# A change to a kernel

A Trainium2 kernel in raw Bass. Each change is traced through the code before it is run; then its result is given, and at the end why.

## The inputs

From the reference program:

~~~python
kernel_name = 'mk_vit_tower_cls_d1_tok_img768_r4_82a4fe'
~~~

The reference program's inputs, by name, type and shape:

~~~text
x: float32 [128, 3, 64, 64]
cls_tok: float32 [1, 1, 192]
L0_tok_W: float32 [192, 768]
L0_tok_b: float32 [192]
L0_tok_pos: float32 [1, 16, 192]
L0_attn_w_qkv: float32 [576, 192]
L0_attn_w_proj: float32 [192, 192]
L0_attn_b_proj: float32 [192]
L0_ffn_f_know: float32 [128, 192, 128]
L0_ffn_r_know: float32 [128, 128, 192]
L0_ffn_W_fk: float32 [192, 64]
L0_ffn_b_fk: float32 [64]
L0_ffn_W_rk: float32 [192, 64]
L0_ffn_b_rk: float32 [64]
L0_ffn_emb_fk: float32 [128, 64]
L0_ffn_emb_rk: float32 [128, 64]
~~~

## The kernel

This version passes the check below. Parts that the changes do not touch are left out, as marked.

~~~python
import concourse.bass as bass
from concourse import mybir
from contextlib import ExitStack
B, NPOS, D = 128, 17, 192
IMGS = 7
P = IMGS * NPOS
NT = -(-B // IMGS)
KC = 6
HC = D // 2
NH, DH = 12, 16
NN, R, DS, K = 128, 128, 64, 4
BS = 64
NBLK = -(-(NT * P * K // BS + NN) // 8) * 8
ITS = NBLK // 8
ROWS = NBLK * BS
HI = ROWS // 128
MAXB = -(-NT * P // BS)
PARTS = NT - 3
FCOLS = NN * R // PARTS
CI, CM, CO, CU, CE, CB, CT, CP, CN, CG = 0, 128, 247, 375, 503, 505, 505 + NBLK, 505 + NBLK + MAXB, 506 + NBLK + MAXB, 634 + NBLK + MAXB
CR = CG + 96
NC = CR + NT
MAGIC = 1.5 * 2 ** 23
def constants(np):
    c = np.zeros((128, NC), np.float32)
    p = np.arange(128)
    c[:, CI:CI + 128] = np.eye(128)
    c[:, CM:CM + P] = (p[:, None] // NPOS) == (np.arange(P)[None] // NPOS)
    c[:, CO:CO + 128] = p[None]
    c[:, CU:CU + 128] = p[:, None] < p[None]
    c[:, CE] = (p // DH) % 2 == 0
    c[:, CE + 1] = (p // DH) % 2 == 1
    c[:, CB:CB + NBLK] = np.arange(NBLK)[None]
    c[:, CT:CT + MAXB] = BS * np.arange(MAXB)[None]
    c[:, CP] = ROWS + p
    c[:, CN:CN + 128] = p[:, None] <= p[None]
    c[:, CG:CG + 96] = (p[:, None] // DH) == (np.arange(96)[None] // DH)
    c[:, CR:CR + NT] = np.arange(NT)[None] * P + p[:, None]
    return c
def vit_block(nc, xt_d, wt_d, bias_d, wqkv_d, wproj_d, bproj_d, wmid_d, bmid_d, emb_d, f_d, r_d, const_d, out_d):
    f32, bf16, i32, u32 = mybir.dt.float32, mybir.dt.bfloat16, mybir.dt.int32, mybir.dt.uint32
    ALU, ACT, AX = mybir.AluOpType, mybir.ActivationFunctionType, mybir.AxisListType
    ds = bass.ds
    ctx = ExitStack()
    with ctx:
        def sb(name, shape, dt=f32):
            return ctx.enter_context(nc.sbuf_tensor(name, shape, dt))
        def ps(name):
            return ctx.enter_context(nc.psum_tensor(name, [128, 512], f32))
        def sem(name):
            return ctx.enter_context(nc.semaphore(name))
        x2_d = nc.dram_tensor("x2", [NT * P, D], f32, kind="Internal").ap()
        ys_d = nc.dram_tensor("ys", [ROWS, R], f32, kind="Internal").ap()
        h_d = nc.dram_tensor("h", [NT * P, R], f32, kind="Internal").ap()
        zs_d = nc.dram_tensor("zs", [ROWS, D], f32, kind="Internal").ap()
        W = sb("W", [128, NN * 2 * R])
        CST = sb("CST", [128, NC])
        H = sb("H", [P, NT, D])
        X2W = sb("X2W", [128, NT * D])
        X2 = X2W[0:P].rearrange("p (t d) -> p t d", d=D)
        XBT = X2W[:, 0:2048].rearrange("p (g c) -> p g c", g=4)
        M = sb("M", [P, NT, 2 * NN], bf16)
        MPRE = sb("MPRE", [P, NT + 1, 2 * NN], bf16)
        XBW = sb("XBW", [128, 8 * D])
        XB = XBW[:].rearrange("p (g a d) -> p g a d", g=4, a=2)
        HOT_HI = XBW[0:P, 0:8 * HI].rearrange("p (j k n) -> p j k n", j=2, k=K)
        TOPA = sb("TOPA", [P, NT, 2, K])
        IDXF = sb("IDXF", [P, NT, 2 * K])
        ZS = sb("ZS", [P, NT, 2])
        WTS = sb("WTS", [P, NT, 2, K])
        WSUM = sb("WSUM", [P, NT, 2])
        SLOT = sb("SLOT", [P, 2, NT, K])
        LOHI = sb("LOHI", [P, 2, 2, K])
        IDST = sb("IDST", [128, 2, K], i32)
        IDG = sb("IDG", [128, 4, 2], i32)
        TAB = sb("TAB", [128, 2, HI], i32)
        HSTG = sb("HSTG", [P, 2, R])
        G = sb("G", [128, 2, K, D])
        YB = [t[0:BS].rearrange("p (b d) -> p b d", d=D) for t in (G[:].rearrange("p j k d -> p (j k d)"), X2W[:, 2048:2048 + 8 * D])]
        JUNK = sb("JUNK", [P, K, NN], bf16)
        HOT_LO = [t[0:P, 0:2 * K * NN].rearrange("p (j k n) -> p j k n", j=2, k=K) for t in (G[:].rearrange("p j k d -> p (j k d)"), X2W)]
        SQ = sb("SQ", [P, K, NN])
        NB = sb("NB", [128, 2], bf16)
        NBF = sb("NBF", [128, 2])
        NBR = sb("NBR", [128, 2, 128], bf16)
        END = sb("END", [128, 2])
        GE = sb("GE", [128, 2, NBLK], bf16)
        ETF = sb("ETF", [1, 2, NBLK])
        ETAB = sb("ETAB", [1, 2, NBLK], i32)
        UB = sb("UB", [128, 128], bf16)
        UIB = sb("UIB", [128, 128], bf16)
        ONES = sb("ONES", [128, 128], bf16)
        THR = sb("THR", [128, MAXB])
        TICK = sb("TICK", [128, 5])
        used = [NN * R]
        def front(parts, shape, dt=f32):
            n = 1
# ... lines 98 to 109 left out
        XT = front(128, [2, KC, P])
        WT = front(128, [KC, D])
        WQKV = front(HC, [2, 3 * D])
        WPROJ = front(HC, [2, D])
        WMID = front(HC, [2, 2 * DS])
        BMID = front(128, [2])
        EMB = front(128, [2 * DS])
        ESQ = front(128, [2 * DS])
        ENS = front(128, [6, 2])
        EBD = front(128, [2 * NN])
        BIASE = front(P, [2, D])
        BPROJ = front(P, [D])
        LNC = front(P, [4])
        Y = front(P, [2, D])
        X2P = front(P, [2, D])
        YT = front(HC, [2, 2, P])
        QK = front(HC, [2, 4, P])
        Q = front(HC, [2, 2, 2, P])
        EX = front(HC, [4, P])
        RX = front(HC, [4, P])
        V32 = front(P, [2, NH, 2 * DH])
        KS = front(HC, [2, IMGS])
        QKS = front(HC, [2, P])
        SM = front(P, [3, 2, 2, P])
        RD = front(HC, [2, P])
        OT = front(HC, [2, 2, P])
        X2T = front(HC, [2, 2, P])
        MID = front(128, [2, P])
        L = front(P, [2, 2 * NN])
        EJ = front(P, [2, NN])
        ST = front(P, [2, 6])
        MV = front(P, [4, 2])
        RS = front(P, [4, 6])
        TOPP = front(P, [2, 2, 8])
        IDXP = front(P, [2, 2, 8], u32)
        IDXS = front(P, [2, 2 * K])
        NM = front(P, [2, 2])
        MP = front(P, [2, NN], bf16)
        ID = CST[:, CI:CI + 128]
        IMASK = CST[0:P, CM:CM + P]
        IOTA = CST[0:P, CO:CO + NN]
        PB = [ps(f"PB{i}") for i in range(8)]
        PE_PROJ, PE_E = PB[0][0:P, 0:D], PB[1][0:P, 0:D]
        PE_YT = PB[3][0:HC, 0:2 * P].rearrange("p (c t) -> p c t", c=2)
        PE_X2T = PB[3][0:HC, 2 * P:4 * P].rearrange("p (c t) -> p c t", c=2)
        PE_QK = PB[2][0:HC, 0:4 * P].rearrange("p (c t) -> p c t", c=4)
        PE_S = [PB[3 + r][0:P, 0:4 * P].rearrange("p (c e t) -> p c e t", c=2, e=2) for r in range(3)]
        PE_V = PB[6][0:P, 0:D]
        PE_O = PB[6][0:HC, 0:2 * P].rearrange("p (c t) -> p c t", c=2)
        PE_DEN = PB[0][0:HC, D:D + 2 * P].rearrange("p (c t) -> p c t", c=2)
        PE_L, PE_MID = PB[7][0:P, 0:2 * NN], PB[7][:, 2 * NN:2 * NN + P]
        names = """met1 met3 metf metr loaded consts_in misc_set eb_sq eb_sum eb_sqrt eb_n1 eb_n2 eb_n3 eb_n4 eb_n5 eb_norm eb_T eb_ready
            x_in0 x_in1 emb_done emb_evac st1 stats1 rs1a rs1b rs1c rs1d rs1e rs1f rstd1 y_ready yT_done yT_evac qk_done act_qk qk_ready
            v_done v_ready s_done s_masked o_done o_rec oT_ready den_done qmask_ready ks_ready qks_ready pick0 pick1 hb_ready proj_done h2_ready st2 stats2
            rs2a rs2b rs2c rs2d rs2e rs2f rstd2 x2_ready x2_kept x2T_done x2T_evac mid_done mid_evac log_done log_evac max_done idx_done
            topk_done idx_kept negmax z_done m_ready mpre_ready
            f_in f_in_upper r_in x2_stored cnt_done nb_cmp nb_ready nbr_ready base_done end_ready ge_ready etab_done etf_ready etab_ready
            w1 w2 w3 w4 w5 w6 weights_ready
            rank_done slot_ready sc1 sc2 sc3 hi_ready lohi_ready lo_sq hot_lo hot_hi hot_used tab_done tab_ready
            gidx_ready gath0 gath1 comb1 comb2 comb3 hstg_ready h_stored0 h_stored1
            g2idx_ready g2a0 g2a1 comb21 comb22 comb23 comb24 out_ready out_stored""".split()
        S = {n: sem(n) for n in names}
        class Stage:
            def __init__(self, n):
                self.idx_ready = sem(f"{n}_idx_ready")
                self.rows_in = [sem(f"{n}_rows_in{i}") for i in range(4)]
                self.rows_T, self.rows_T_evac = sem(f"{n}_rows_T"), sem(f"{n}_rows_T_evac")
                self.mm_done, self.mm_evac = sem(f"{n}_mm_done"), sem(f"{n}_mm_evac")
                self.stored = [sem(f"{n}_stored{i}") for i in range(2)]
        FEAT, REST = Stage("feat"), Stage("rest")
        block = ctx.enter_context(nc.Block())
        def need(eng, s, val):
            if not isinstance(val, int) or val > 0:
                eng.wait_ge(S[s] if isinstance(s, str) else s, val)
        def apart(eng):
            eng.wait_ge(S["consts_in"], 16)
        def tile_loop(eng, body, first, last, head, tail):
            assert (last + 1 - tail - first - head) % 2 == 0 and (first + head) % 2 == 0
            for i in range(first, first + head):
                body(i, i % 2)
            with eng.Fori(0, (last + 1 - tail - first - head) // 2) as u:
                body(u * 2 + (first + head), 0)
                body(u * 2 + (first + head + 1), 1)
            for i in range(last + 1 - tail, last + 1):
                body(i, i % 2)
        def front_loop(eng, body):
            tile_loop(eng, body, 0, NT + 4, 6, 6)
        def on(i, s):
            return not isinstance(i, int) or 0 <= i - s < NT
        def pair_sem(i, j):
            return 8 * (i - j) + 16
        @block.sync
        def _(sp):
            sp.dma_start(CST[:], const_d).then_inc(S["consts_in"], 16)
            for dst, src in ((WT, wt_d), (BIASE, bias_d), (WQKV, wqkv_d), (EMB, emb_d),
                             (BMID[:, 0:1], bmid_d), (WPROJ, wproj_d), (BPROJ, bproj_d), (WMID, wmid_d)):
                sp.dma_start(dst, src).then_inc(S["loaded"], 16)
            def load_x(i, j):
                need(sp, "emb_done", i - 1)
                sp.dma_start(XT[:, j], xt_d[ds(i, 1)].rearrange("a p c t -> (a p) c t")).then_inc(S[f"x_in{j}"], 16)
                if not isinstance(i, int):
                    part = i - 2
                    sp.dma_start(W[0:HC, ds(part * FCOLS, FCOLS)], f_d[:, ds(part * FCOLS, FCOLS)]).then_inc(S["f_in"], 16)
            tile_loop(sp, load_x, 0, NT - 1, 2, 1)
            sp.wait_ge(S["x2_kept"], NT)
            sp.dma_start(x2_d.rearrange("(t p) d -> p t d", p=P), X2).then_inc(S["x2_stored"], 16)
            sp.wait_ge(S["m_ready"], 2 * NT)
            sp.wait_ge(S["z_done"], NT)
            sp.wait_ge(S["x2_kept"], NT)
            sp.wait_ge(S["idx_kept"], NT)
            sp.wait_ge(S["negmax"], NT)
            for q in (2, 3):
                sp.dma_start(W[0:HC, q * 8192:(q + 1) * 8192], f_d[:, q * 8192:(q + 1) * 8192]).then_inc(S["f_in_upper"], 16)
            def experts(st, dst, n):
                def step(i, j):
                    need(sp, st.mm_evac, 2 * i + 2)
                    sp.dma_start(dst[ds(i * 8 * BS, 8 * BS)].rearrange("(b p) d -> p b d", p=BS),
                                 YB[j][:, :, 0:n]).then_inc(st.stored[j], 16)
                tile_loop(sp, step, 0, ITS - 1, 2, 2)
            experts(FEAT, ys_d, R)
            sp.wait_ge(FEAT.mm_done, 2 * ITS)
            for q in range(4):
                sp.dma_start(W[:, q * 6144:(q + 1) * 6144], r_d[:, q * 6144:(q + 1) * 6144]).then_inc(S["r_in"], 16)
            def store_h(i, j):
                need(sp, "hstg_ready", i + 1)
                sp.dma_start(h_d[ds(i * P, P)], HSTG[:, j]).then_inc(S[f"h_stored{j}"], 16)
            tile_loop(sp, store_h, 0, NT - 1, 2, 1)
            experts(REST, zs_d, D)
            def store(i, j):
                need(sp, "out_ready", i + 1)
                sp.dma_start(out_d[ds(i, 1)].rearrange("a t d -> (a t) d"),
                             H[:, ds(i, 1)].rearrange("p a d -> p (a d)")).then_inc(S["out_stored"], 16)
            tile_loop(sp, store, 0, NT - 1, 2, 1)
            sp.wait_ge(S["out_stored"], 16 * NT)
        @block.tensor
        def _(pe):
# ... lines 246 to 248 left out
            pe.wait_ge(S["eb_norm"], 1)
            tr(PB[7][:, 0:128], ESQ, ID).then_inc(S["eb_T"], 1)
            def step(i, j):
                a, b, c, d, e, ja, jb, jc, jd, je = i - 1, i - 2, i - 3, i - 4, i - 5, 1 - j, j, 1 - j, j, 1 - j
# ... lines 253 to 311 left out
                if on(i, 4):
                    need(pe, "mid_evac", d + 1)
                    if isinstance(d, int) and d == 0:
                        pe.wait_ge(S["eb_ready"], 1)
                    mm(PE_L, MID[:, jd], EBD, start=True, stop=True).then_inc(S["log_done"], 1)
                if on(i, 2):
                    need(pe, "v_ready", a + 1 if on(i, 1) else b + 1)
                    if not on(i, 1):
                        need(pe, "oT_ready", b)
                    for r in range(3):
                        need(pe, "s_masked", 3 * b + r + 1)
                        for cc in range(2):
                            for odd in range(2):
                                last = mm(PE_O[32 * r:32 * r + 32, cc], V32[:, jb, 6 * cc + 2 * r + odd], SM[:, r, cc, odd],
                                          start=(odd == 0), stop=(odd == 1))
                    last.then_inc(S["o_done"], 1)
            front_loop(pe, step)
            pe.wait_ge(S["mpre_ready"], NT)
            pe.wait_ge(S["misc_set"], 1)
            for q in range(2):
                last = mm(PB[0][:, q:q + 1], MPRE[:, NT, q * NN:(q + 1) * NN], ONES[0:P, 0:1], start=True, stop=True)
            last.then_inc(S["cnt_done"], 1)
            pe.wait_ge(S["nbr_ready"], 1)
            mm(PB[0][:, 2:4], UIB[:], NB[:], start=True, stop=True).then_inc(S["base_done"], 1)
            pe.wait_ge(S["ge_ready"], 1)
            for q in range(2):
                last = mm(PB[6 + q][0:1, 0:NBLK], ONES[:, 0:1], GE[:, q], start=True, stop=True)
            last.then_inc(S["etab_done"], 1)
            def rank(q, i, j):
                need(pe, "slot_ready", i - 1 + q * NT)
                o = PB[2 + j][0:P, 0:NN]
                mm(o, NBR[:, q, 0:P], UB[:], start=True, stop=False)
                mm(o, UB[0:P, 0:P], M[:, ds(i, 1), q * NN:(q + 1) * NN].rearrange("p a n -> p (a n)"), start=False, stop=False)
                mm(o, ONES[0:P, 0:P], MPRE[:, ds(i, 1), q * NN:(q + 1) * NN].rearrange("p a n -> p (a n)"),
                   start=False, stop=True).then_inc(S["rank_done"], 1)
            def table(q, i, j):
                need(pe, "hot_lo", i + 1 + q * NT)
                need(pe, "hot_hi", i + 1 + q * NT)
                for k in range(K):
                    last = mm(PB[1][:, 0:HI], HOT_LO[q][:, j, k], HOT_HI[:, j, k], start=isinstance(i, int) and i + k == 0,
                              stop=isinstance(i, int) and i == NT - 1 and k == K - 1)
                last.then_inc(S["hot_used"], 1)
            def tables(q):
                rank(q, 0, 0)
                rank(q, 1, 1)
                def step(i, j):
                    table(q, i, j)
                    if not isinstance(i, int) or i + 2 < NT:
                        rank(q, i + 2, j)
                tile_loop(pe, step, 0, NT - 1, 2, 3)
            tables(0)
            def experts(st, q, na, m, n, wcol):
                def turn(i, j, h):
                    need(pe, st.rows_in[2 * j + h], 16 * (i - j) + 32)
                    need(pe, st.rows_T_evac, 2 * i + h - 3)
                    for a in range(2):
                        for cc in range(na):
                            t = a * na + cc
                            last = tr(PB[2 * j + h][0:m, t * 128:(t + 1) * 128], XB[:, 2 * j + h, a, cc * m:(cc + 1) * m], ID)
                    last.then_inc(st.rows_T, 1)
                def product(i, j, h):
                    _, e = nc.values_load_multi_w_load_instructions(ETAB[0:1, q, ds(i * 8 + 4 * h, 4)], engines=[mybir.EngineType.PE],
                                                                    min_val=0, max_val=(NN - 1) * wcol,
                                                                    skip_runtime_bounds_check_because="ETAB is clamped to the last neuron")
                    need(pe, st.rows_T_evac, 2 * i + h + 1)
                    need(pe, st.mm_evac, 2 * i + h - 1)
                    for b in range(4):
                        o = PB[4 + 2 * h + b // 2][0:BS, (b % 2) * n:(b % 2) * n + n]
                        for cc in range(na):
                            col = ((b // 2) * na + cc) * 128 + (b % 2) * BS
                            last = mm(o, XBT[0:m, 2 * j + h, col:col + BS], W[0:m, ds(e[b] + cc * n, n)], start=(cc == 0), stop=(cc == na - 1))
                    last.then_inc(st.mm_done, 1)
                turn(0, 0, 0)
                def step(i, j):
                    turn(i, j, 1)
                    product(i, j, 0)
                    if not isinstance(i, int) or i + 1 < ITS:
                        turn(i + 1, 1 - j, 0)
                    product(i, j, 1)
                tile_loop(pe, step, 0, ITS - 1, 2, 2)
            pe.wait_ge(S["etab_ready"], 1)
            pe.wait_ge(S["f_in"], 16 * PARTS)
            pe.wait_ge(S["f_in_upper"], 32)
            experts(FEAT, 0, 2, HC, R, 2 * R)
            tables(1)
            pe.wait_ge(S["r_in"], 64)
            experts(REST, 1, 1, 128, D, D)
        @block.scalar
        def _(act):
            A = nc.scalar.activation
# ... lines 402 to 405 left out
            def step(i, j):
                a, b, c, d, e, ja, jb, jc, jd, je = i - 1, i - 2, i - 3, i - 4, i - 5, 1 - j, j, 1 - j, j, 1 - j
                if on(i, 1):
                    need(act, "yT_done", a + 1)
                    need(act, "v_done", a - 1)
                    nc.scalar.copy(YT[:, ja], PE_YT).then_inc(S["yT_evac"], 1)
                if on(i, 5):
                    need(act, "negmax", e + 1)
                    need(act, "z_done", e)
                    for q in range(2):
                        last = A(EJ[:, q], L[:, je, q * NN:(q + 1) * NN], ACT.Exp, bias=NM[:, je, q:q + 1],
                                 accum_out=ZS[:, ds(e, 1), q:q + 1].rearrange("p a q -> p (a q)"))
                    last.then_inc(S["z_done"], 1)
                if on(i, 1):
                    need(act, "qk_done", a + 1)
                    need(act, "qk_ready", a)
                    A(EX, PE_QK, ACT.Exp)
                    A(RX, PE_QK, ACT.Relu).then_inc(S["act_qk"], 1)
                    need(act, "v_done", a + 1)
                    need(act, "o_done", a - 1)
                    if isinstance(a, int) and a == 0:
                        act.wait_ge(S["misc_set"], 1)
                    v32 = V32[:, ja].rearrange("p (h e) d -> p h e d", e=2)
                    v = PE_V.rearrange("p (h e d) -> p h e d", e=2, d=DH)
                    nc.scalar.copy(v32[:, :, 0, 0:DH], v[:, :, 0])
                    nc.scalar.copy(v32[:, :, 1, DH:2 * DH], v[:, :, 1]).then_inc(S["v_ready"], 1)
                if on(i, 4):
                    need(act, "x2T_done", d + 1)
                    need(act, "mid_done", d - 1)
                    nc.scalar.copy(X2T[:, jd], PE_X2T).then_inc(S["x2T_evac"], 1)
                if on(i, 1):
                    need(act, "qk_ready", a + 1)
                    need(act, "s_done", 3 * (a - 1))
                    for odd in range(2):
                        last = A(Q[:, ja, :, odd], QK[:, ja, 0:2], ACT.Copy, scale=CST[0:HC, CE + odd:CE + odd + 1])
                    last.then_inc(S["qmask_ready"], 1)
                if on(i, 4):
                    need(act, "mid_done", d + 1)
                    need(act, "log_done", d - 1)
                    A(MID[:, jd], PE_MID, ACT.Identity, bias=BMID[:, 0:1]).then_inc(S["mid_evac"], 1)
                    need(act, "log_done", d + 1)
                    need(act, "idx_done", d - 1)
                    nc.scalar.copy(L[:, jd], PE_L).then_inc(S["log_evac"], 1)
            front_loop(act, step)
            def tables(q):
                def step(i, j):
                    need(act, "lohi_ready", i + 1 + q * NT)
                    need(act, "hot_lo", i + q * NT)
                    for k in range(K):
                        last = A(SQ[:, k], IOTA, ACT.Square, bias=LOHI[:, j, 1, k:k + 1])
                    last.then_inc(S["lo_sq"], 1)
                    need(act, "lo_sq", i + 1 + q * NT)
                    need(act, "hot_used", i - 1 + q * NT)
                    A(HOT_LO[q][:, j], SQ[:], ACT.Relu, scale=-1.0, bias=1.0).then_inc(S["hot_lo"], 1)
                tile_loop(act, step, 0, NT - 1, 2, 3)
            tables(0)
            act.wait_ge(S["w1"], 1)
            A(WTS[:], WTS[:], ACT.Exp).then_inc(S["w2"], 1)
            def experts(st, q, m, w):
                def stage(i, j, h):
                    nc.scalar.copy(IDG[:, 2 * j + h], TAB[:, q, ds(i * 4 + 2 * h, 2)]).then_inc(st.idx_ready, 1)
                act.wait_ge(S["tab_ready"], q + 1)
                for g in range(4):
                    stage(g // 2, g // 2, g % 2)
                def step(i, j):
                    for h in range(2):
                        need(act, st.rows_T, 2 * i + h + 1)
                        if not isinstance(i, int) or i + 2 < ITS:
                            stage(i + 2, j, h)
                        need(act, st.mm_done, 2 * i + h - 3)
                        nc.scalar.copy(XBT[0:m, 2 * j + h, 0:w], PB[2 * j + h][0:m, 0:w]).then_inc(st.rows_T_evac, 1)
                tile_loop(act, step, 0, ITS - 1, 2, 2)
            experts(FEAT, 0, HC, 512)
            tables(1)
            experts(REST, 1, 128, 256)
        @block.vector
        def _(dve):
            V = nc.vector
# ... lines 484 to 498 left out
            V.tensor_tensor(BIASE[:, 0], BIASE[:, 0], BIASE[:, 1], ALU.add).then_inc(S["misc_set"], 1)
            V.tensor_tensor(ESQ, EMB, EMB, ALU.mult).then_inc(S["eb_sq"], 1)
            dve.wait_ge(S["eb_sq"], 1)
            V.tensor_reduce(ENS[:, 0], ESQ.rearrange("p (q d) -> p q d", q=2), axis=AX.X, op=ALU.add).then_inc(S["eb_sum"], 1)
# ... lines 503 to 506 left out
            dve.wait_ge(S["eb_n2"], 1)
            V.tensor_tensor(ENS[:, 3], ENS[:, 3], ENS[:, 0], ALU.mult).then_inc(S["eb_n3"], 1)
            dve.wait_ge(S["eb_n3"], 1)
            V.tensor_tensor(ENS[:, 3], ENS[:, 3], ENS[:, 1], ALU.add).then_inc(S["eb_n4"], 1)
            dve.wait_ge(S["eb_n4"], 1)
            V.tensor_scalar(ENS[:, 4], ENS[:, 3], 0.5, 1e-8, ALU.mult, ALU.add).then_inc(S["eb_n5"], 1)
            dve.wait_ge(S["eb_n5"], 1)
            V.reciprocal(ENS[:, 5], ENS[:, 4]).then_inc(S["eb_n5"], 1)
            dve.wait_ge(S["eb_n5"], 2)
            V.tensor_tensor(ESQ.rearrange("p (q d) -> p q d", q=2), EMB.rearrange("p (q d) -> p q d", q=2),
                            ENS[:, 5].rearrange("p (q o) -> p q o", o=1).broadcast_to([128, 2, DS]), ALU.mult).then_inc(S["eb_norm"], 1)
            dve.wait_ge(S["eb_T"], 1)
            V.tensor_copy(EBD[0:DS, 0:NN], PB[7][0:DS, 0:NN])
            V.tensor_copy(EBD[DS:128, NN:2 * NN], PB[7][DS:128, 0:NN]).then_inc(S["eb_ready"], 1)
            dve.wait_ge(S["misc_set"], 1)
            def row(buf, t):
                return buf[:, ds(t, 1)].rearrange("p a d -> p (a d)")
            def pick(e, je, k):
                for q in range(2):
                    m, at = MP[:, q], IDXS[:, je, q * K + k:q * K + k + 1]
                    if k == 0:
                        need(dve, "m_ready", 2 * e)
                        V.tensor_scalar(m, IOTA, at, None, ALU.is_equal).then_inc(S[f"pick{q}"], 1)
                    else:
                        need(dve, f"pick{q}", e * (K - 1) + k)
                        V.scalar_tensor_tensor(row(M, e)[:, q * NN:(q + 1) * NN] if k == K - 1 else m, IOTA, at, m,
                                               ALU.is_equal, ALU.add).then_inc(S[f"pick{q}" if k < K - 1 else "m_ready"], 1)
            def step(i, j):
                a, b, c, d, e, ja, jb, jc, jd, je = i - 1, i - 2, i - 3, i - 4, i - 5, 1 - j, j, 1 - j, j, 1 - j
                if on(i, 1):
                    need(dve, "rstd1", a + 1)
                    need(dve, "yT_done", a - 1)
                    V.tensor_scalar(Y[:, ja], row(H, a), MV[:, ja, 0:1], RS[:, ja, 5:6], ALU.subtract, ALU.mult).then_inc(S["y_ready"], 1)
                if on(i, 4):
                    need(dve, "rstd2", d + 1)
                    need(dve, "x2_kept", d - 1)
                    need(dve, "x2T_done", d - 1)
                    V.tensor_scalar(X2P[:, jd], row(H, d), MV[:, 2 + jd, 0:1], RS[:, 2 + jd, 5:6], ALU.subtract, ALU.mult).then_inc(S["x2_ready"], 1)
                if on(i, 5):
                    apart(dve)
# ... lines 547 to 557 left out
                if on(i, 5):
                    need(dve, "max_done", e + 1)
                    need(dve, "z_done", e - 1)
                    V.tensor_scalar(NM[:, je], TOPP[:, je, :, 0], -1.0, None, ALU.mult).then_inc(S["negmax"], 1)
                    for q in range(2):
                        last = V.max_index(IDXP[:, je, q], TOPP[:, je, q], L[:, je, q * NN:(q + 1) * NN])
# ... lines 564 to 582 left out
                if on(i, 1):
                    need(dve, "act_qk", a + 1)
                    need(dve, "s_done", 3 * (a - 1))
                    V.scalar_tensor_tensor(QK[:, ja], EX, 1.0, RX, ALU.min, ALU.add).then_inc(S["qk_ready"], 1)
                if on(i, 5):
                    need(dve, "topk_done", e + 1)
# ... lines 589 to 597 left out
                if on(i, 1):
                    need(dve, "ks_ready", a + 1)
                    need(dve, "den_done", a)
                    V.tensor_tensor(QKS.rearrange("p c (m t) -> p (c m) t", m=IMGS), QK[:, ja, 0:2].rearrange("p c (m t) -> p (c m) t", m=IMGS),
                                    KS.rearrange("p c (m o) -> p (c m) o", o=1).broadcast_to([HC, 2 * IMGS, NPOS]),
                                    ALU.mult).then_inc(S["qks_ready"], 1)
                if on(i, 0):
                    apart(dve)
# ... lines 606 to 615 left out
                def mask(r):
                    need(dve, "s_done", 3 * b + r + 1)
                    V.tensor_tensor(SM[:, r].rearrange("p c e t -> p (c e) t"), PE_S[r].rearrange("p c e t -> p (c e) t"),
                                    IMASK.rearrange("p (o t) -> p o t", o=1).broadcast_to([P, 4, P]), ALU.mult).then_inc(S["s_masked"], 1)
                if on(i, 2):
                    need(dve, "o_done", b)
# ... lines 622 to 625 left out
                if on(i, 2):
# ... lines 627 to 629 left out
                    need(dve, "proj_done", b - 1)
                    V.tensor_tensor(OT[:, jb], PE_O, RD, ALU.mult).then_inc(S["oT_ready"], 1)
            front_loop(dve, step)
            dve.wait_ge(S["cnt_done"], 1)
            for q in range(2):
                V.tensor_scalar(THR[:], CST[:, CT:CT + MAXB], PB[0][:, q:q + 1], 0.0, ALU.is_lt, ALU.add,
                                accum_out=NBF[:, q:q + 1]).then_inc(S["nb_cmp"], 1)
                dve.wait_ge(S["nb_cmp"], q + 1)
            V.tensor_copy(NB[:], NBF[:]).then_inc(S["nb_ready"], 1)
            for q in range(2):
                last = V.tensor_scalar(NBR[:, q], ONES[:], NBF[:, q:q + 1], float(BS), ALU.mult, ALU.mult)
            last.then_inc(S["nbr_ready"], 1)
            dve.wait_ge(S["base_done"], 1)
            V.tensor_copy(END[:], PB[0][:, 2:4]).then_inc(S["end_ready"], 1)
            dve.wait_ge(S["end_ready"], 1)
            for q in range(2):
                last = V.tensor_scalar(GE[:, q], CST[:, CB:CB + NBLK], END[:, q:q + 1], None, ALU.is_ge)
            last.then_inc(S["ge_ready"], 1)
            def slots(q, i, j):
                need(dve, "rank_done", i + 1 + q * NT)
                for k in range(K):
                    last = V.scalar_tensor_tensor(JUNK[:, k], IOTA, IDXF[:, ds(i, 1), q * K + k:q * K + k + 1].rearrange("p a k -> p (a k)"),
                                                  PB[2 + j][0:P, 0:NN], ALU.is_equal, ALU.mult,
                                                  accum_out=SLOT[:, q, ds(i, 1), k:k + 1].rearrange("p a k -> p (a k)"))
                last.then_inc(S["slot_ready"], 1)
            def split(q, i, j):
                n = i + 1 + q * NT
                at = SLOT[:, q, ds(i, 1)].rearrange("p a k -> p (a k)")
                hi, lo = LOHI[:, j, 0], LOHI[:, j, 1]
                need(dve, "slot_ready", n)
                need(dve, "lo_sq", n - 2)
                V.tensor_scalar(hi, at, 1 / 128, -63.5 / 128, ALU.mult, ALU.add).then_inc(S["sc1"], 1)
                need(dve, "sc1", n)
                V.tensor_scalar(hi, hi, MAGIC, None, ALU.add).then_inc(S["sc2"], 1)
                need(dve, "sc2", n)
                V.tensor_scalar(hi, hi, MAGIC, None, ALU.subtract).then_inc(S["hi_ready"], 1)
                need(dve, "hi_ready", n)
                V.scalar_tensor_tensor(lo, hi, 128.0, at, ALU.mult, ALU.subtract).then_inc(S["lohi_ready"], 1)
            def hot_hi(q, i, j):
                need(dve, "hot_used", i - 1 + q * NT)
                for k in range(K):
                    last = V.tensor_scalar(HOT_HI[:, j, k], CST[0:P, CB:CB + HI], LOHI[:, j, 0, k:k + 1], CST[0:P, ds(CR + i, 1)],
                                           ALU.is_equal, ALU.mult)
                last.then_inc(S["hot_hi"], 1)
            def table(q):
                dve.wait_ge(S["hot_used"], NT * (q + 1))
                V.tensor_copy(TAB[:, q], PB[1][:, 0:HI]).then_inc(S["tab_ready"], 1)
            def tables0(i, j):
                slots(0, i, j)
                split(0, i, j)
                hot_hi(0, i, j)
            tile_loop(dve, tables0, 0, NT - 1, 2, 3)
            table(0)
            dve.wait_ge(S["etab_done"], 1)
            for q in range(2):
                last = V.tensor_scalar(ETF[:, q], PB[6 + q][0:1, 0:NBLK], float(NN - 1), float((2 * R, D)[q]), ALU.min, ALU.mult)
            last.then_inc(S["etf_ready"], 1)
            dve.wait_ge(S["etf_ready"], 1)
            V.tensor_copy(ETAB[:], ETF[:]).then_inc(S["etab_ready"], 1)
            dve.wait_ge(S["z_done"], NT)
            V.tensor_tensor(WTS[:], TOPA[:], TOPA[:, :, :, 0:1].broadcast_to([P, NT, 2, K]), ALU.subtract).then_inc(S["w1"], 1)
            V.reciprocal(ZS[:], ZS[:]).then_inc(S["w3"], 1)
            dve.wait_ge(S["w2"], 1)
            dve.wait_ge(S["w3"], 1)
            def over_k(t):
                return t[:].rearrange("p t (q o) -> p t q o", o=1).broadcast_to([P, NT, 2, K])
            V.tensor_tensor(WTS[:], WTS[:], over_k(ZS), ALU.mult).then_inc(S["w4"], 1)
            dve.wait_ge(S["w4"], 1)
            V.tensor_reduce(WSUM[:], WTS[:], axis=AX.X, op=ALU.add).then_inc(S["w5"], 1)
# ... lines 699 to 702 left out
            dve.wait_ge(S["w6"], 1)
            V.tensor_tensor(WTS[:], WTS[:], over_k(WSUM), ALU.mult).then_inc(S["weights_ready"], 1)
            def experts(st, n):
                def step(i, j):
                    if not isinstance(i, int) or i >= 2:
                        dve.wait_ge(st.stored[j], 8 * (i - j))
                    for h in range(2):
                        need(dve, st.mm_done, 2 * i + h + 1)
                        for u in range(2):
                            last = V.tensor_copy(YB[j][:, 4 * h + 2 * u:4 * h + 2 * u + 2, 0:n],
                                                 PB[4 + 2 * h + u][0:BS, 0:2 * n].rearrange("p (b n) -> p b n", b=2))
                        last.then_inc(st.mm_evac, 1)
                tile_loop(dve, step, 0, ITS - 1, 2, 2)
            experts(FEAT, R)
            dve.wait_ge(S["weights_ready"], 1)
            def idx1(i, j):
                if not isinstance(i, int) or i >= 2:
                    dve.wait_ge(S[f"gath{j}"], 32 * (i - j))
                V.tensor_copy(IDST[0:P, j], SLOT[:, 0, ds(i, 1)].rearrange("p a k -> p (a k)")).then_inc(S["gidx_ready"], 1)
            def weight(i, q, k):
                return WTS[:, ds(i, 1), q, k:k + 1].rearrange("p a k -> p (a k)")
            def combine1(i, j):
                dve.wait_ge(S[f"gath{j}"], 32 * (i - j) + 64)
                if not isinstance(i, int) or i >= 2:
                    dve.wait_ge(S[f"h_stored{j}"], 8 * (i - j))
                g, h = G[0:P, j], HSTG[:, j]
                V.tensor_scalar(h, g[:, 0, 0:R], weight(i, 0, 0), None, ALU.mult).then_inc(S["comb1"], 1)
                need(dve, "comb1", i + 1)
                V.scalar_tensor_tensor(h, g[:, 1, 0:R], weight(i, 0, 1), h, ALU.mult, ALU.add).then_inc(S["comb2"], 1)
                need(dve, "comb2", i + 1)
                V.scalar_tensor_tensor(h, g[:, 2, 0:R], weight(i, 0, 2), h, ALU.mult, ALU.add).then_inc(S["comb3"], 1)
                need(dve, "comb3", i + 1)
                V.scalar_tensor_tensor(h, g[:, 3, 0:R], weight(i, 0, 3), h, ALU.mult, ALU.add).then_inc(S["hstg_ready"], 1)
            idx1(0, 0)
            idx1(1, 1)
            def middle(i, j):
                slots(1, i, j)
                split(1, i, j)
                hot_hi(1, i, j)
                combine1(i, j)
                if not isinstance(i, int) or i + 2 < NT:
                    idx1(i + 2, j)
            tile_loop(dve, middle, 0, NT - 1, 2, 3)
            table(1)
            experts(REST, D)
            def idx2(i, j):
                if not isinstance(i, int) or i >= 2:
                    dve.wait_ge(S[f"g2a{j}"], 32 * (i - j))
                V.tensor_copy(IDST[0:P, j], SLOT[:, 1, ds(i, 1)].rearrange("p a k -> p (a k)")).then_inc(S["g2idx_ready"], 1)
            def finish(i, j):
                dve.wait_ge(S[f"g2a{j}"], 32 * (i - j) + 64)
                for k in range(K):
                    last = V.scalar_tensor_tensor(row(H, i), G[0:P, j, k], weight(i, 1, k), row(H, i), ALU.mult, ALU.add)
                    if k < K - 1:
                        last.then_inc(S[f"comb2{k + 1}"], 1)
                        need(dve, f"comb2{k + 1}", i + 1)
                last.then_inc(S["out_ready"], 1)
                if not isinstance(i, int) or i + 2 < NT:
                    idx2(i + 2, j)
            idx2(0, 0)
# ... lines 763 to 765 left out
        def _(pool):
            GP = nc.gpsimd
            pool.wait_ge(S["consts_in"], 16)
            pool.wait_ge(S["misc_set"], 1)
            def rstd(m, r, s, t):
                def c(k):
                    return RS[:, r, k:k + 1]
                GP.tensor_tensor(c(0), MV[:, m, 1:2], LNC[:, 1:2], ALU.add).then_inc(S[s + "a"], 1)
                need(pool, s + "a", t + 1)
                GP.tensor_tensor(c(1), c(0), LNC[:, 0:1], ALU.pow).then_inc(S[s + "b"], 1)
                need(pool, s + "b", t + 1)
                GP.tensor_tensor(c(2), c(1), c(1), ALU.mult).then_inc(S[s + "c"], 1)
                need(pool, s + "c", t + 1)
                GP.tensor_tensor(c(3), c(2), c(0), ALU.mult).then_inc(S[s + "d"], 1)
                need(pool, s + "d", t + 1)
                GP.tensor_tensor(c(4), c(3), LNC[:, 0:1], ALU.mult).then_inc(S[s + "e"], 1)
                need(pool, s + "e", t + 1)
                GP.tensor_tensor(c(3), c(4), LNC[:, 2:3], ALU.add).then_inc(S[s + "f"], 1)
                need(pool, s + "f", t + 1)
                GP.tensor_tensor(c(5), c(3), c(1), ALU.mult).then_inc(S["rstd" + s[2]], 1)
            def step(i, j):
                a, b, c, d, e, ja, jb, jc, jd, je = i - 1, i - 2, i - 3, i - 4, i - 5, 1 - j, j, 1 - j, j, 1 - j
                if on(i, 4):
                    need(pool, "x2_ready", d + 1)
                    GP.tensor_copy(X2[:, ds(d, 1)].rearrange("p a d -> p (a d)"), X2P[:, jd]).then_inc(S["x2_kept"], 1)
                if on(i, 3):
                    need(pool, "stats2", c + 1)
                    need(pool, "x2_ready", c - 1)
                    rstd(2 + jc, 2 + jc, "rs2", c)
                if on(i, 5):
                    need(pool, "topk_done", e + 1)
                    GP.tensor_copy(IDXF[:, ds(e, 1)].rearrange("p a k -> p (a k)"), IDXS[:, je]).then_inc(S["idx_kept"], 1)
                if on(i, 2):
                    need(pool, "y_ready", b + 1)
                    h = H[:, ds(b, 1)].rearrange("p a d -> p (a d)")
                    GP.tensor_tensor(h, h, BPROJ, ALU.add).then_inc(S["hb_ready"], 1)
                if on(i, 0):
                    need(pool, "stats1", i + 1)
                    need(pool, "y_ready", i - 1)
                    rstd(j, j, "rs1", i)
                if on(i, 5):
                    need(pool, "m_ready", 2 * e + 2)
                    need(pool, "mpre_ready", e)
                    GP.tensor_tensor(MPRE[:, ds(e + 1, 1)].rearrange("p a n -> p (a n)"), MPRE[:, ds(e, 1)].rearrange("p a n -> p (a n)"),
                                     M[:, ds(e, 1)].rearrange("p a n -> p (a n)"), ALU.add).then_inc(S["mpre_ready"], 1)
            front_loop(pool, step)
            def meet(site, col, n):
                need(pool, f"met{site}", n)
                GP.tensor_tensor(TICK[:, col:col + 1], TICK[:, 4:5], TICK[:, 4:5], ALU.add).then_inc(S[f"met{site}"], 1)
            def off(ids, j, k):
                return bass.IndirectOffsetOnAxis(ap=ids[:, j, k:k + 1], axis=0)
            def experts(st, site, col, src, n):
                def step(i, j):
                    for h in range(2):
                        need(pool, st.idx_ready, 2 * i + h + 1)
                        need(pool, st.rows_T, 2 * i + h - 3)
                        meet(site, col, 2 * i + h)
                        for a in range(2):
                            pool.indirect_dma_start(out=XB[:, 2 * j + h, a, 0:n], out_offset=None, in_=src, in_offset=off(IDG, 2 * j + h, a),
                                                    bounds_check=NT * P - 1, oob_is_err=False).then_inc(st.rows_in[2 * j + h], 16)
                tile_loop(pool, step, 0, ITS - 1, 2, 2)
            pool.wait_ge(S["x2_stored"], 16)
            experts(FEAT, "f", 0, x2_d, D)
            pool.wait_ge(FEAT.stored[0], 16 * (ITS // 2))
            pool.wait_ge(FEAT.stored[1], 16 * (ITS // 2))
            def gather_y(i, j):
                need(pool, "gidx_ready", i + 1)
                need(pool, "hstg_ready", i - 1)
                meet(1, 1, i)
                for k in range(K):
                    pool.indirect_dma_start(out=G[:, j, k, 0:R], out_offset=None, in_=ys_d, in_offset=off(IDST, j, k),
                                            bounds_check=ROWS - 1, oob_is_err=False).then_inc(S[f"gath{j}"], 16)
            tile_loop(pool, gather_y, 0, NT - 1, 2, 1)
            pool.wait_ge(S["h_stored0"], 16 * ((NT + 1) // 2))
            pool.wait_ge(S["h_stored1"], 16 * (NT // 2))
# ... lines 841 to 843 left out
            def gather_z(i, j):
                need(pool, "g2idx_ready", i + 1)
                need(pool, "out_ready", i - 1)
                meet(3, 3, i)
                for k in range(K):
                    pool.indirect_dma_start(out=G[:, j, k], out_offset=None, in_=zs_d, in_offset=off(IDST, j, k),
                                            bounds_check=ROWS - 1, oob_is_err=False).then_inc(S[f"g2a{j}"], 16)
            tile_loop(pool, gather_z, 0, NT - 1, 2, 1)
def kernel(x, cls_tok, L0_tok_W, L0_tok_b, L0_tok_pos, L0_attn_w_qkv, L0_attn_w_proj, L0_attn_b_proj, L0_ffn_f_know,
# ... lines 853 to 862 left out
    def halves(w):
        return w.reshape(2, HC, -1).transpose(1, 0, 2)
    bias = np.zeros((IMGS, NPOS, 2, D), np.float32)
# ... lines 866 to 884 left out
    args = [nc.dram_tensor(k, v.shape, mybir.dt.from_np(v.dtype), kind="ExternalInput").ap() for k, v in arrays.items()]
    out = nc.dram_tensor("out", [NT, P, D], mybir.dt.float32, kind="ExternalOutput").ap()
# ... lines 887 to 890 left out
~~~

## The check

Each version is built for the chip and then run in the instruction-level simulator with its race detector on. The run must end, and the outputs must be finite and agree with the reference within bounds. A version can fail by a data race, a semaphore race, a deadlock, NaN or inf, wrong values, a read of memory that it has not written, or a refusal by the build. The simulator fills memory that was never written with NaN and refuses most reads of bytes that still belong to an earlier tile.

## Change 1, to the kernel above

~~~diff
--- before.py
+++ after.py
@@ -18,8 +18,8 @@
 PARTS = NT - 3
 FCOLS = NN * R // PARTS
 CI, CM, CO, CU, CE, CB, CT, CP, CN, CG = 0, 128, 247, 375, 503, 505, 505 + NBLK, 505 + NBLK + MAXB, 506 + NBLK + MAXB, 634 + NBLK + MAXB
-CR = CG + 96
-NC = CR + NT
+CR, CQ = CG + 96, CG + 96 + NT
+NC = CQ + NT
 MAGIC = 1.5 * 2 ** 23
 def constants(np):
     c = np.zeros((128, NC), np.float32)
@@ -36,6 +36,7 @@
     c[:, CN:CN + 128] = p[:, None] <= p[None]
     c[:, CG:CG + 96] = (p[:, None] // DH) == (np.arange(96)[None] // DH)
     c[:, CR:CR + NT] = np.arange(NT)[None] * P + p[:, None]
+    c[:, CQ:CQ + NT] = -c[:, CR:CR + NT]
     return c
 def vit_block(nc, xt_d, wt_d, bias_d, wqkv_d, wproj_d, bproj_d, wmid_d, bmid_d, emb_d, f_d, r_d, const_d, out_d):
     f32, bf16, i32, u32 = mybir.dt.float32, mybir.dt.bfloat16, mybir.dt.int32, mybir.dt.uint32
@@ -85,7 +86,6 @@
         NBR = sb("NBR", [128, 2, 128], bf16)
         END = sb("END", [128, 2])
         GE = sb("GE", [128, 2, NBLK], bf16)
-        ETF = sb("ETF", [1, 2, NBLK])
         ETAB = sb("ETAB", [1, 2, NBLK], i32)
         UB = sb("UB", [128, 128], bf16)
         UIB = sb("UIB", [128, 128], bf16)
@@ -163,7 +163,7 @@
             v_done v_ready s_done s_masked o_done o_rec oT_ready den_done qmask_ready ks_ready qks_ready pick0 pick1 hb_ready proj_done h2_ready st2 stats2
             rs2a rs2b rs2c rs2d rs2e rs2f rstd2 x2_ready x2_kept x2T_done x2T_evac mid_done mid_evac log_done log_evac max_done idx_done
             topk_done idx_kept negmax z_done m_ready mpre_ready
-            f_in f_in_upper r_in x2_stored cnt_done nb_cmp nb_ready nbr_ready base_done end_ready ge_ready etab_done etf_ready etab_ready
+            f_in f_in_upper r_in x2_stored cnt_done nb_cmp nb_ready nbr_ready base_done end_ready ge_ready etab_done etab_ready
             w1 w2 w3 w4 w5 w6 weights_ready
             rank_done slot_ready sc1 sc2 sc3 hi_ready lohi_ready lo_sq hot_lo hot_hi hot_used tab_done tab_ready
             gidx_ready gath0 gath1 comb1 comb2 comb3 hstg_ready h_stored0 h_stored1
@@ -198,6 +198,11 @@
             return not isinstance(i, int) or 0 <= i - s < NT
         def pair_sem(i, j):
             return 8 * (i - j) + 16
+        def hot_hi(eng, ns, q, i, j):
+            need(eng, "lohi_ready", i + 1 + q * NT)
+            need(eng, "hot_used", i - 1 + q * NT)
+            ns.tensor_tensor(HOT_HI[:, j], CST[0:P, CB:CB + HI].rearrange("p (o n) -> p o n", o=1).broadcast_to([P, K, HI]),
+                             LOHI[:, j, 0].rearrange("p (k o) -> p k o", o=1).broadcast_to([P, K, HI]), ALU.is_equal).then_inc(S["hot_hi"], 1)
         @block.sync
         def _(sp):
             sp.dma_start(CST[:], const_d).then_inc(S["consts_in"], 16)
@@ -335,7 +340,7 @@
             mm(PB[0][:, 2:4], UIB[:], NB[:], start=True, stop=True).then_inc(S["base_done"], 1)
             pe.wait_ge(S["ge_ready"], 1)
             for q in range(2):
-                last = mm(PB[6 + q][0:1, 0:NBLK], ONES[:, 0:1], GE[:, q], start=True, stop=True)
+                last = mm(PB[6 + q][0:1, 0:NBLK], UB[:, NN - 1:NN], GE[:, q], start=True, stop=True)
             last.then_inc(S["etab_done"], 1)
             def rank(q, i, j):
                 need(pe, "slot_ready", i - 1 + q * NT)
@@ -447,6 +452,10 @@
                     need(act, "idx_done", d - 1)
                     nc.scalar.copy(L[:, jd], PE_L).then_inc(S["log_evac"], 1)
             front_loop(act, step)
+            act.wait_ge(S["etab_done"], 1)
+            for q in range(2):
+                last = A(ETAB[:, q], PB[6 + q][0:1, 0:NBLK], ACT.Copy, scale=float((2 * R, D)[q]))
+            last.then_inc(S["etab_ready"], 1)
             def tables(q):
                 def step(i, j):
                     need(act, "lohi_ready", i + 1 + q * NT)
@@ -456,7 +465,7 @@
                     last.then_inc(S["lo_sq"], 1)
                     need(act, "lo_sq", i + 1 + q * NT)
                     need(act, "hot_used", i - 1 + q * NT)
-                    A(HOT_LO[q][:, j], SQ[:], ACT.Relu, scale=-1.0, bias=1.0).then_inc(S["hot_lo"], 1)
+                    A(HOT_LO[q][:, j], SQ[:], ACT.Relu, scale=CST[0:P, ds(CQ + i, 1)], bias=CST[0:P, ds(CR + i, 1)]).then_inc(S["hot_lo"], 1)
                 tile_loop(act, step, 0, NT - 1, 2, 3)
             tables(0)
             act.wait_ge(S["w1"], 1)
@@ -658,6 +667,7 @@
                 hi, lo = LOHI[:, j, 0], LOHI[:, j, 1]
                 need(dve, "slot_ready", n)
                 need(dve, "lo_sq", n - 2)
+                need(dve, "hot_hi", n - 2)
                 V.tensor_scalar(hi, at, 1 / 128, -63.5 / 128, ALU.mult, ALU.add).then_inc(S["sc1"], 1)
                 need(dve, "sc1", n)
                 V.tensor_scalar(hi, hi, MAGIC, None, ALU.add).then_inc(S["sc2"], 1)
@@ -665,27 +675,16 @@
                 V.tensor_scalar(hi, hi, MAGIC, None, ALU.subtract).then_inc(S["hi_ready"], 1)
                 need(dve, "hi_ready", n)
                 V.scalar_tensor_tensor(lo, hi, 128.0, at, ALU.mult, ALU.subtract).then_inc(S["lohi_ready"], 1)
-            def hot_hi(q, i, j):
-                need(dve, "hot_used", i - 1 + q * NT)
-                for k in range(K):
-                    last = V.tensor_scalar(HOT_HI[:, j, k], CST[0:P, CB:CB + HI], LOHI[:, j, 0, k:k + 1], CST[0:P, ds(CR + i, 1)],
-                                           ALU.is_equal, ALU.mult)
-                last.then_inc(S["hot_hi"], 1)
             def table(q):
                 dve.wait_ge(S["hot_used"], NT * (q + 1))
                 V.tensor_copy(TAB[:, q], PB[1][:, 0:HI]).then_inc(S["tab_ready"], 1)
             def tables0(i, j):
-                slots(0, i, j)
+                if not isinstance(i, int) or i + 1 < NT:
+                    slots(0, i + 1, 1 - j)
                 split(0, i, j)
-                hot_hi(0, i, j)
+            slots(0, 0, 0)
             tile_loop(dve, tables0, 0, NT - 1, 2, 3)
             table(0)
-            dve.wait_ge(S["etab_done"], 1)
-            for q in range(2):
-                last = V.tensor_scalar(ETF[:, q], PB[6 + q][0:1, 0:NBLK], float(NN - 1), float((2 * R, D)[q]), ALU.min, ALU.mult)
-            last.then_inc(S["etf_ready"], 1)
-            dve.wait_ge(S["etf_ready"], 1)
-            V.tensor_copy(ETAB[:], ETF[:]).then_inc(S["etab_ready"], 1)
             dve.wait_ge(S["z_done"], NT)
             V.tensor_tensor(WTS[:], TOPA[:], TOPA[:, :, :, 0:1].broadcast_to([P, NT, 2, K]), ALU.subtract).then_inc(S["w1"], 1)
             V.reciprocal(ZS[:], ZS[:]).then_inc(S["w3"], 1)
@@ -735,13 +734,15 @@
                 V.scalar_tensor_tensor(h, g[:, 3, 0:R], weight(i, 0, 3), h, ALU.mult, ALU.add).then_inc(S["hstg_ready"], 1)
             idx1(0, 0)
             idx1(1, 1)
+            slots(1, 0, 0)
             def middle(i, j):
-                slots(1, i, j)
-                split(1, i, j)
-                hot_hi(1, i, j)
+                if not isinstance(i, int) or i + 1 < NT:
+                    slots(1, i + 1, 1 - j)
                 combine1(i, j)
                 if not isinstance(i, int) or i + 2 < NT:
                     idx1(i + 2, j)
+                split(1, i, j)
+                hot_hi(dve, V, 1, i, j)
             tile_loop(dve, middle, 0, NT - 1, 2, 3)
             table(1)
             experts(REST, D)
@@ -824,6 +825,7 @@
                             pool.indirect_dma_start(out=XB[:, 2 * j + h, a, 0:n], out_offset=None, in_=src, in_offset=off(IDG, 2 * j + h, a),
                                                     bounds_check=NT * P - 1, oob_is_err=False).then_inc(st.rows_in[2 * j + h], 16)
                 tile_loop(pool, step, 0, ITS - 1, 2, 2)
+            tile_loop(pool, lambda i, j: hot_hi(pool, GP, 0, i, j), 0, NT - 1, 2, 3)
             pool.wait_ge(S["x2_stored"], 16)
             experts(FEAT, "f", 0, x2_d, D)
             pool.wait_ge(FEAT.stored[0], 16 * (ITS // 2))
~~~

### Trace

1. The hunks in order.
 - Constants: `CR, CQ = CG + 96, CG + 96 + NT`, `NC = CQ + NT`; the CQ columns hold `-c[:, CR:CR + NT]`.
 - `ETF` and `etf_ready` are removed.
 - A shared `hot_hi(eng, ns, q, i, j)` is one `tensor_tensor` over [P, K, HI], touching HOT_HI, LOHI, `lohi_ready`, `hot_used`, `hot_hi`.
 - PE: the etab matmul's stationary operand becomes `UB[:, NN - 1:NN]` (PB[6], PB[7]).
 - ACT: writes ETAB from PB[6]/PB[7] and increments `etab_ready`; HOT_LO gets pointer scale and bias.
 - DVE: `split` gains `need(dve, "hot_hi", n - 2)`; the old `hot_hi` and the ETF block go; `slots` runs one tile ahead in `tables0` and `middle`, with JUNK, SLOT, PB[2], PB[3].
 - Pool: a `tile_loop` of `hot_hi` with q=0 before `experts(FEAT, ...)`.

2. Numbers. NT=19, P=119, NBLK=272, ITS=34, HI=136, CG=942, CR=1038, CQ=1057, NC=1076. CST grows by 19 floats per partition (76 bytes) and ETF returns 2176 bytes, so space does not grow.

3. Token values. Before, HOT_HI carried the token and HOT_LO was 0 or 1. Now HOT_LO is Relu(t - t*SQ), with t = 119*i + p. SQ=0 gives t; SQ≥1 gives at most 0, so 0. HOT_HI is 0 or 1. The product in PB[1] is the same, and token 0 gives 0 either way. HOT_LO is a view of the f32 tensors G and X2W, so t up to 2260 is exact. Scale and bias are [P, 1] operands, which the Trainium skill's ScalarE page allows per partition. CST is already read by ACT as IOTA.

4. ETAB value. Is the removed minimum of 127 replaced? The copy into UB is in left-out lines, but its uses in `rank` (exclusive prefix) match CU, p < column. Column 127 is 1 for p=0..126 and 0 for p=127. END is nondecreasing, so the count over the first 127 neurons equals min(count over 128, 127). The products are whole numbers up to 127*256=32512, exact in fp32 and int32. The value agrees.

5. ETAB order. PE increments `etab_done`; ACT executes `act.wait_ge(S["etab_done"], 1)`, reads banks 6 and 7, and increments `etab_ready` on the second copy. PE executes `pe.wait_ge(S["etab_ready"], 1)` before FEAT products write banks 4 to 7. Meanwhile `rank` uses PB[2]/PB[3] and `table` PB[1]. No bank is shared. ACT reaches this block right after `front_loop`, and PE's path to `etab_done` does not need ACT's table stage, so there is no cycle.

6. HOT_HI on Pool, q=0. All operands are SBUF and start at partition 0: CST broadcast over K, LOHI broadcast over HI, output f32 [119, 4, 136]. Extents agree. The loop has 2 head tiles, 14 in Fori (i=2..15) and 3 tail tiles, and 14 is even. At i=0 the waits are `lohi_ready`≥1 and none for `hot_used`; at i=2, ≥3 and ≥1; at i=18, ≥19 and ≥17. PE's table(i-2) has read slot j by then. The Trainium skill does not say whether GPSIMD accepts `is_equal`; it is an elementwise comparison.

7. Are LOHI slots overwritten too early? Split(i) now waits `hot_hi` ≥ i-1, which covers hot_hi(i-2) on the same j, and `lo_sq` ≥ i-1 covers ACT. For q=1, i=2 it waits for 20 and DVE has issued 21. This holds.

8. Can two producers of `hot_hi` mix? Pool makes increments 1..19. DVE's q=1 increments come after `table(0)` waits `hot_used`≥19, which PE reaches only after `hot_hi`≥19. PE's first q=1 wait is for 20. The counts are separated.

9. XBW: Pool's HOT_HI writes against its later gathers into XB. The chain hot_hi, `hot_used`, `tab_ready`, `idx_ready` stands before the first gather, so this reuse is ordered.

10. Deadlock from running ahead? PE issues rank 0 and rank 1, then table(0) and rank(2). DVE runs slots(0), slots(1), split(0). Split(0) lets ACT and Pool feed table(0), then rank(2) (needs `slot_ready`≥1) releases slots(2). Middle, i=7: slots(8) needs rank(8), issued after table(6), which needs split(6), done in the previous step. Last, i=18: slots is skipped. For q=1, `combine1` needs gathers fed by `idx1`, issued two ahead. It advances.

11. PSUM banks: slots(i+1) passes 1-j, the parity rank(i+1) used. Rank(i+2) writes bank 2+j after `slot_ready`≥i+1, which covers slots(i). No conflict there.

12. JUNK. Every `slots` call writes `JUNK[:, k]` for k=0..3, with no index on i or j. Before, split(i) followed slots(i) and waited `slot_ready` ≥ n, so slots(i+1) started after the earlier writes had completed. Does the new order keep that? In steady state split(i-1) stands between slots(i) and slots(i+1). Its waits on `sc1`, `sc2` and `hi_ready` are for DVE instructions issued behind slots(i). The Trainium skill calls the VectorE queue strict FIFO, and the kernel's `last.then_inc` idiom relies on a later completion covering earlier ones. Steady state holds.

13. The first pair, q=0: `slots(0, 0, 0)`, then tables0(0,0) immediately calls `slots(0, 1, 1)`. The only wait between them is `rank_done`≥2. Rank(1) on PE needs `slot_ready` ≥ 0, which `need` drops. Both ranks can be finished before slots(0) begins. So nothing waits for slots(0)'s JUNK[:, k] writes before slots(1) writes the same bytes. The same holds at `slots(1, 0, 0)` and `slots(1, 1, 1)`: `rank_done`≥21, and rank(1,1) needs only `slot_ready`≥19, met in the first pass.

14. Does a write after write on one engine count? The Trainium skill's VectorE page says the per-op DRAIN is a start-to-start gap, not a data-visibility fence, and asks for a semaphore for same-engine read-after-write; it does not state the write-after-write case. The printed code gives strong signs. JUNK has K slices although nothing printed reads it. ACT waits `need(act, "z_done", e)` on its own semaphore before rewriting the scratch EJ, and `meet` waits on `met` before rewriting TICK. Those waits serve only an overwrite by the same engine. The pair in step 13 lacks one.

15. Weighing. Values, ETAB, HOT_HI, LOHI, banks and progress all close. What remains is the unordered overwrite of JUNK between the first two `slots` calls of each pass, present on every schedule; the q=0 pair is met first. JUNK's contents are never used, so values would stay right, and only a detector that exempts same-engine overwrites would let it through. Small doubts remain over Pool `is_equal`. The forecast is a data race on JUNK in the first pass.

Verdict before the run: it fails with a data race (chance of passing: 22 in 100).

### Result

The version was refused by the build.

~~~text
AssertionError: tensor_tensor on nc.gpsimd: is_equal with in0 dt.float32, in1 dt.float32 and out dt.float32 has no Pool-engine datapath: with a floating-point out the Pool engine runs only pow, or add, subtract and mult on floating-point inputs (neuron-cc: NCC_IBIR766 "the Pool engine only supports pow/add/subtract/mult for float TensorTensor", or NCC_IXCG966 / NCC_IXCG083 when in0 is a 32- or 64-bit integer); use nc.vector.tensor_tensor
  line 828, in _: tile_loop(pool, lambda i, j: hot_hi(pool, GP, 0, i, j), 0, NT - 1, 2, 3)
  line 189, in tile_loop: body(i, i % 2)
  line 828, in <lambda>: tile_loop(pool, lambda i, j: hot_hi(pool, GP, 0, i, j), 0, NT - 1, 2, 3)
  line 204, in hot_hi: ns.tensor_tensor(HOT_HI[:, j], CST[0:P, CB:CB + HI].rearrange("p (o n) -> p o n", o=1).broadcast_to([P, K, HI]),
~~~

## Trying a fix

The build refuses `ns.tensor_tensor(..., ALU.is_equal)` when `ns` is `GP`: in a `tensor_tensor` with a floating-point output the Pool engine runs only pow, add, subtract and mult, and here in0, in1 and out are all float32. The added `tile_loop(pool, lambda i, j: hot_hi(pool, GP, 0, i, j), ...)` brings this about; the q=1 call uses `V`. Step 6 raised the question but let it stand. A repair can produce the q=0 comparisons on an engine that has them in this form. The Vector engine does, and the shared helper can follow `split(0, i, j)` as it already follows `split(1, i, j)`. Step 13 also names unwaited `JUNK` overwrites by the first two `slots` calls of each pass; a wait on the previous `slot_ready` in `slots` covers both pairs.

~~~diff
--- before.py
+++ after.py
@@ -657,4 +657,5 @@
             def slots(q, i, j):
                 need(dve, "rank_done", i + 1 + q * NT)
+                need(dve, "slot_ready", i + q * NT)
                 for k in range(K):
                     last = V.scalar_tensor_tensor(JUNK[:, k], IOTA, IDXF[:, ds(i, 1), q * K + k:q * K + k + 1].rearrange("p a k -> p (a k)"),
@@ -683,4 +684,5 @@
                     slots(0, i + 1, 1 - j)
                 split(0, i, j)
+                hot_hi(dve, V, 0, i, j)
             slots(0, 0, 0)
             tile_loop(dve, tables0, 0, NT - 1, 2, 3)
@@ -826,5 +828,4 @@
                                                     bounds_check=NT * P - 1, oob_is_err=False).then_inc(st.rows_in[2 * j + h], 16)
                 tile_loop(pool, step, 0, ITS - 1, 2, 2)
-            tile_loop(pool, lambda i, j: hot_hi(pool, GP, 0, i, j), 0, NT - 1, 2, 3)
             pool.wait_ge(S["x2_stored"], 16)
             experts(FEAT, "f", 0, x2_d, D)
~~~

No Pool comparison remains. For q=0 the Vector engine waits for its own `lohi_ready` and for `hot_used` of i-1, which PE reaches from earlier tiles, so no cycle forms. `slots(i)` waits for `slot_ready` of i + q*NT, whose increments were all issued before it; this orders the `JUNK` overwrites. Space is unchanged. Remaining risks are the pointer scale and bias in `HOT_LO`, the int32 `ETAB` write by the Scalar engine, and a fault in left-out lines; a pass is likely. Chance of passing: 85 in 100.

The patched version passed the check.

The run confirms that the comparison builds on the Vector engine and that the whole version passes; it was not run on a chip. The patch cures the fault for the check. It gives up the change's move of the q=0 comparisons to Pool. The added `slot_ready` wait was not tested alone, so no run proves a race on `JUNK`; if step 12's reading of the steady state holds, one wait between the first two `slots` calls of each pass would be a narrower place for it, but that form was not run.

## Why change 1 failed

The build message supplies the deciding rule: the Pool engine has no datapath for this floating-point comparison as a `tensor_tensor`. Shapes, waits and values play no part. Before the change the same comparison was a `V.tensor_scalar` on the Vector engine, which kept these lines clear of the rule. The dtypes follow from `sb`, whose default is `f32`, so they were float before the move as well.

On a chip. The build refuses this version, so no program exists and nothing reaches a chip.

The trace in hindsight. Step 6 reached the right instruction and moved on with "it is an elementwise comparison"; step 15 kept only a small doubt. The printed code gave a warning: every printed arithmetic call on `GP` in the passing kernel uses `ALU.add`, `ALU.mult` or `ALU.pow`, while every printed `ALU.is_equal` sits on `V`. That is evidence, not proof; the rule itself is in the message.

The forecast fault, the overwrite of `JUNK[:, k]` in step 13, was neither confirmed nor refuted, since the build stopped first. The patched version orders that pair with `need(dve, "slot_ready", i + q * NT)`. The kernel before the change has no such wait and passes, but there `split(i)` waits for `slot_ready` of tile i before the next `slots` call.

Step 12's closure of the steady state rests on queue order and the `last.then_inc` idiom: `split(i-1)` waits for `slot_ready` of tile i-1, not of tile i. The patched version waits for tile i directly before `slots(i+1)`.

To carry over. When a change moves an elementwise instruction from the Vector engine to Pool, check its ALU operation against the input and output dtypes that Pool accepts: per the build message, a `tensor_tensor` there with a floating-point output runs only pow, or add, subtract and mult on floating-point inputs.
